# A change to a kernel

A Trainium2 kernel in raw Bass. Each change is traced through the code before it is run; then its result is given, and at the end why.

## The inputs

From the reference program:

~~~python
kernel_name = 'mk_hybrid_d1_jaxref_r8_f1d7cb'
~~~

The reference program's inputs, by name, type and shape:

~~~text
L0_attn_a_hidden_states: float32 [1, 2048, 256]
L0_attn_a_Wq: float32 [256, 384]
L0_attn_a_Wk: float32 [256, 384]
L0_attn_a_Wv: float32 [256, 384]
L0_attn_a_Wa: float32 [256, 6]
L0_attn_a_Wb: float32 [256, 6]
L0_attn_a_Wg: float32 [256, 384]
L0_attn_a_Wo: float32 [384, 256]
L0_attn_a_conv_q: float32 [384, 4]
L0_attn_a_conv_k: float32 [384, 4]
L0_attn_a_conv_v: float32 [384, 4]
L0_attn_a_rms_w: float32 [64]
L0_attn_b_Wq: float32 [256, 256]
L0_attn_b_Wkv: float32 [256, 64]
L0_attn_b_Wk: float32 [64, 256]
L0_attn_b_Wv: float32 [64, 256]
L0_attn_b_Wo: float32 [256, 256]
L0_ffn_gate_up_proj: float32 [8, 352, 256]
L0_ffn_down_proj: float32 [8, 256, 176]
L0_ffn_router_w: float32 [8, 256]
~~~

## The kernel

This version passes the check below. Parts that the changes do not touch are left out, as marked.

~~~python
from contextlib import ExitStack
import numpy as np
import concourse.bass as bass
from concourse import mybir
P = 128
F32 = mybir.dt.float32
F32R = mybir.dt.float32r
BF16 = mybir.dt.bfloat16
I32 = mybir.dt.int32
U32 = mybir.dt.uint32
ALU = mybir.AluOpType
ACT = mybir.ActivationFunctionType
AX = mybir.AxisListType
T, D = 2048, 256
KD = D // P
CH = 512
NCH = T // CH
TPC = CH // P
PAD = 4
EPS = 1e-5
HA, HV, TAPS = 6, 64, 4
# ... lines 22 to 25 left out
SLOT_TILES = 23
HB, HD = 16, 16
LAT = 64
PERSIST = 16
WIN = PERSIST + 2 * P
HG = HB // 2
STK = 3 * HD
# ... lines 33 to 35 left out
def now(it, k=1, n=1):
    return (it + 1) * n + k
def before(it, k=1, n=1):
    return it * n + k
def build(nc, t, out):
    ctx = ExitStack()
    with ctx:
        def sb(name, shape, dt=F32):
            return ctx.enter_context(nc.sbuf_tensor(name, shape, dt))
        def sem(name):
            return ctx.enter_context(nc.semaphore(name))
        early_sems = []
        def early_sem(name):
            early_sems.append(nc.alloc_semaphore(name=name))
            return early_sems[-1]
        x = sb("x_tok", [P, T // P * D])
        xTh = sb("xTh", [P, KD, PAD + T], F32R)
        xTl = sb("xTl", [P, KD, PAD + T], F32R)
        xn = sb("xn", [P, T // P, D])
        stats = sb("stats", [P, TPC, 6])
        meanvar = sb("meanvar", [P, TPC, 2])
        rstd = sb("rstd", [P, TPC])
        vareps = sb("vareps", [P, TPC])
        minus_half = sb("minus_half", [P, 32])
        ident = sb("ident_sb", [P, P])
        bank = [ctx.enter_context(nc.psum_tensor(f"bank{i}", [P, 2, CH], F32)) for i in range(4)]
# ... lines 62 to 65 left out
        def xcols(it, t0=0, n=TPC):
            return x[:, bass.ds(it * (TPC * D) + t0 * D, n * D)]
        class Tail:
            def __init__(self, ph, base=0):
# ... lines 70 to 112 left out
        def tail_pe(pe, tl, it):
            pe.wait_ge(tl.xn_ready, now(it + tl.turn0, TPC, TPC))
            for k in range(KD):
                for i in range(TPC):
                    last = pe.transpose(psY[:, k, i * P:(i + 1) * P], xn[:, it * TPC + i, k * P:(k + 1) * P], ident[:])
# ... lines 118 to 178 left out
        recurrence(nc, ctx, rec_ctx, rec_wts, x, xn, xTh, xTl, yT, psY, bank, tl, credit, tail_stats_dve, tail_xn_dve, tail_split_dve,
                   tail_pool, tail_pe, tail_act, early_sem, ident, minus_half, m)
        nc.clear_and_free_semaphores(early_sems)
        nc.all_engine_barrier()
        ffn_sems = {}
# ... lines 184 to 191 stand in the diff
def recurrence_weights(nc, ctx, prep, t, sem):
    def sb(name, shape, dt=F32):
        return ctx.enter_context(nc.sbuf_tensor(name, shape, dt))
# ... lines 195 to 197 left out
    woh, wol = sb("woh", [P, GT, D], F32R), sb("wol", [P, GT, D], F32R)
# ... lines 199 to 205 left out
    def pb(name, shape, dt=F32):
        return prep.enter_context(nc.sbuf_tensor(name, shape, dt))
# ... lines 208 to 229 left out
    def load(sp):
        for dst, src in loads:
            sp.dma_start(dst, src).then_inc(a_in, 16)
# ... lines 233 to 245 left out
        for h, l, raw in ((wvh, wvl, wv_raw), (wabh, wabl, wab_raw)):
# ... lines 247 to 265 left out
        for h, l, raw in ((wgh, wgl, wg_raw), (woh, wol, wo_raw)):
# ... lines 267 to 270 left out
def recurrence(nc, octx, ctx, wts, x, xn, xTh, xTl, yT, psY, bank, tl, credit, tail_stats_dve, tail_xn_dve, tail_split_dve,
               tail_pool, tail_pe, tail_act, osem, ident, minus_half, m):
    wfh, wfl, wvh, wvl, wgh, wgl, woh, wol, wabh, wabl, sel, selr, headsum, convv, rmsw, sscale = wts
    with ctx:
        def sb(name, shape, dt=F32):
            return ctx.enter_context(nc.sbuf_tensor(name, shape, dt))
        sem = osem
# ... lines 278 to 328 left out
        ROUTED_AT = NCH // 2
        SENT_AHEAD = 12
        with nc.Block() as block:
            @block.tensor
            def _(pe):
                credit(pe, (vg_ready, NVG), (f_ready, 1), (ab_ready, 1), (beta_ready, 1), (alpha_ready, 1),
                       (ss_ready, 1), (rT_ready, 1), (rb_ready, 1), (tl.y_ready, 1), (tl.xT_ready, 1))
                def angles(it, u):
# ... lines 337 to 339 left out
                    for j in range(TAPS):
                        for k in range(KD):
                            cols = bass.ds(it * CH + PAD - TAPS + 1 + j, CH)
                            for wt, xx in ((wfh, xTh), (wfl, xTh), (wfh, xTl)):
                                last = pe.matmul(psV[:, u], wt[:, k, j, u * P:(u + 1) * P], xx[:, k, cols],
# ... lines 345 to 348 left out
                def project(it, dst, wh, wl, c0, c1):
                    n = 0
                    for k in range(KD):
                        cols = bass.ds(it * CH + PAD, CH)
                        for wt, xx in ((wh, xTh), (wl, xTh), (wh, xTl)):
                            last = pe.matmul(dst, wt[:, k, c0:c1], xx[:, k, cols],
# ... lines 355 to 522 left out
            def _(dve):
# ... lines 524 to 541 left out
                def taps(it, j):
                    for i in range(VT):
                        src = vraw[:, i, PAD - TAPS + 1 + j:PAD - TAPS + 1 + j + CH]
# ... lines 545 to 612 left out
                first = Routing(dve, m, 0, 0)
# ... lines 614 to 649 left out
class Routed:
    def __init__(self, nc, octx, t, sem):
        def sb(name, shape, dt=F32):
            return octx.enter_context(nc.sbuf_tensor("f_" + name, shape, dt))
# ... lines 654 to 665 left out
        self.both = sb("both", [P, NE, TH], BF16)
# ... lines 667 to 675 left out
        self.slots = sb("slots", [P, 2, 2, TH], U32)
# ... lines 677 to 681 left out
        self.small_in, self.w_in = sem("f_small_in"), sem("f_w_in")
        self.prep, self.filled = sem("f_prep"), sem("f_filled")
        self.lg_ready, self.pre_ready = sem("f_lg"), sem("f_pre")
        self.route, self.ex_done = sem("f_route"), sem("f_ex")
        self.sent = [sem("f_sent0"), sem("f_sent1")]
        self.y_out = [sem(f"f_y_out{i}") for i in range(YB)]
        self.got = [sem(f"f_got{i}") for i in range(GB)]
        self.mix_done, self.x_new = sem("f_mix"), sem("f_xnew")
        self.st_done, self.mv_done, self.ve_done, self.rstd_done = sem("f_st"), sem("f_mv"), sem("f_ve"), sem("f_rstd")
        self.xn_done, self.xT_done, self.xh_done, self.xl_done = sem("f_xn"), sem("f_xT"), sem("f_xh"), sem("f_xl")
    def load(self, sp, t):
        sp.dma_start(self.r_raw[:], t["wr"].rearrange("(k p) m -> p k m", p=P)).then_inc(self.small_in, 16)
        sp.dma_start(self.t_raw[:], t["tri"]).then_inc(self.small_in, 16)
        sp.dma_start(self.lower[:], t["lower"].broadcast_to([P, NE * NE])).then_inc(self.small_in, 16)
        sp.dma_start(self.tile_index[:], t["tile"]).then_inc(self.small_in, 16)
        for k in range(KD):
            sp.dma_start(self.gu[:, k], t["wgu"][k * P:(k + 1) * P]).then_inc(self.w_in, 16)
        sp.wait_ge(self.prep, 1)
        for h in range(2):
            sp.dma_start(self.xs[h].rearrange("(t p) d -> p t d", p=P),
                         self.zero[:].unsqueeze(1).broadcast_to([P, SLOT_TILES, D])).then_inc(self.filled, 16)
# ... lines 703 to 706 left out
    def prepare(self, dve):
        dve.wait_ge(self.small_in, 64)
        dve.tensor_copy(self.wr[:, :, 0], self.r_raw[:]).then_inc(self.prep, 1)
# ... lines 710 to 717 stand in the diff
NTH = T // P // 2
NU = 2 * NTH
NG = 2 * SLOT_TILES
TAKEN, RANKED, COPIED, EXPERTS_KNOWN, SLOTS_KNOWN, DIFF_KNOWN, SHARED = 2, 10, 12, 19, 29, 32, 35
def routed(turn, h, n):
    return (2 * turn + h) * SHARED + n
def tile_no(turn, j):
    return turn * NG + j
def unit_no(turn, c):
    return turn * NU + c
def uses(n, i, ring):
    return (n - 1 - i) // ring + 1 if n > i else 0
def pe_logits(pe, m, xTh, xTl, h, dst):
    for i in range(NTH):
        cols = slice((h * NTH + i) * P, (h * NTH + i + 1) * P)
        for k in range(KD):
            pe.matmul(dst[:, i * 2 * NE:(i + 1) * 2 * NE], xTh[:, k, cols], m.wr[:, k].rearrange("p a e -> p (a e)"),
                      start=k == 0, stop=True, skip_group_check=True)
            mm = pe.matmul(dst[:, i * 2 * NE:i * 2 * NE + NE], xTl[:, k, cols], m.wr[:, k, 0],
                           start=False, stop=True, skip_group_check=True)
    mm.then_inc(m.lg_ready, 1)
def pe_ranks(pe, m, turn, h, dst):
    pe.wait_ge(m.route, routed(turn, h, RANKED))
    chosen = m.both[:].rearrange("p e i -> p (e i)")
    pe.matmul(dst[:, 0:NE * NTH], m.tri[:], chosen, start=True, stop=True)
    pe.matmul(dst[:, NE * NTH:2 * NE * NTH], m.ones[:], chosen, start=True, stop=True).then_inc(m.pre_ready, 1)
class Routing:
    def __init__(self, dve, m, turn, h):
        self.dve, self.m, self.turn, self.h, self.n = dve, m, turn, h, 0
# ... lines 747 to 750 left out
    def take(self, src):
        dve, m = self.dve, self.m
        parts = src[:, 0:2 * NTH * NE].rearrange("p (t a e) -> p t a e", a=2, e=NE)
        dve.wait_ge(m.lg_ready, 2 * self.turn + self.h + 1)
        self.step(dve.tensor_copy(m.L[:], parts[:, :, 0]))
        self.step(dve.tensor_tensor(m.L[:], m.L[:], parts[:, :, 1], ALU.add))
        assert self.n == TAKEN
    def compare_equal(self):
        dve, m = self.dve, self.m
        by_e = m.L[:].unsqueeze(3).broadcast_to([P, NTH, NE, NE])
        by_j = m.L[:].unsqueeze(2).broadcast_to([P, NTH, NE, NE])
        low = m.lower[:].unsqueeze(1).broadcast_to([P, NTH, NE * NE])
        self.step(dve.tensor_tensor(m.cmp1[:].rearrange("p t (e j) -> p t e j", e=NE), by_j, by_e, ALU.is_ge))
        self.step(dve.tensor_tensor(m.cmp1[:], m.cmp1[:], low, ALU.mult))
    def compare(self):
        dve, m = self.dve, self.m
        by_e = m.L[:].unsqueeze(3).broadcast_to([P, NTH, NE, NE])
        by_j = m.L[:].unsqueeze(2).broadcast_to([P, NTH, NE, NE])
        self.step(dve.tensor_tensor(m.cmp2[:].rearrange("p t (e j) -> p t e j", e=NE), by_j, by_e, ALU.is_gt))
        self.step(dve.tensor_tensor(m.cmp1[:], m.cmp1[:], m.cmp2[:], ALU.max))
    def choose(self):
        dve, m = self.dve, self.m
        by_expert = m.rank[:].rearrange("p t e -> p e t")
        self.step(dve.tensor_reduce(m.rank[:], m.cmp1[:].rearrange("p t (e j) -> p t e j", e=NE), AX.X, ALU.add))
        self.step(dve.tensor_scalar(m.both[:], by_expert, 1.5, None, ALU.is_lt))
        self.step(dve.tensor_scalar(m.pick[:, 0], by_expert, 0.0, None, ALU.is_equal))
        self.step(dve.tensor_scalar(m.pick[:, 1], by_expert, 1.0, None, ALU.is_equal))
        assert self.n == RANKED
    def take_counts(self, src):
        dve, m = self.dve, self.m
        dve.wait_ge(m.pre_ready, 2 * self.turn + self.h + 1)
        self.step(dve.tensor_copy(m.pre[:], src[:, 0:NE * NTH]))
        self.step(dve.tensor_copy(m.tot[:], src[:, NE * NTH:2 * NE * NTH]))
        assert self.n == COPIED
    def experts(self):
        dve, m = self.dve, self.m
        self.step(dve.tensor_reduce(m.cnt[:], m.tot[:].rearrange("p (e i) -> p e i", e=NE), AX.X, ALU.add))
        self.step(dve.tensor_scalar(m.tiles_e[:], m.cnt[:], P / 2 - 0.5, 1.0 / P, ALU.add, ALU.mult))
        self.step(dve.tensor_scalar(m.tiles_e[:], m.tiles_e[:], MAGIC, -MAGIC, ALU.add, ALU.add))
        self.step(dve.tensor_tensor_scan(m.ends[:], m.ones8[:, 0:NE], m.tiles_e[:], 0.0, ALU.mult, ALU.add))
        self.step(dve.tensor_tensor(m.past[:], m.tile_index[:].unsqueeze(2).broadcast_to([1, SLOT_TILES, NE]),
                                    m.ends[0:1].unsqueeze(1).broadcast_to([1, SLOT_TILES, NE]), ALU.is_ge))
        self.step(dve.tensor_reduce(m.eidf[:], m.past[:], AX.X, ALU.add))
        self.step(dve.tensor_scalar(m.eid[:, self.h], m.eidf[:], NE - 1.0, 2.0 * FH, ALU.min, ALU.mult))
        assert self.n == EXPERTS_KNOWN
    def slots(self):
# ... lines 797 to 809 left out
    def difference(self):
        dve, m = self.dve, self.m
        self.step(dve.tensor_tensor(m.prod[:], m.pick[:], m.L[:].rearrange("p i e -> p e i").unsqueeze(1)
                                    .broadcast_to([P, 2, NE, NTH]), ALU.mult))
        self.step(dve.tensor_reduce(m.lv[:], m.prod[:].rearrange("p c e i -> p c i e"), AX.X, ALU.add))
        self.step(dve.tensor_tensor(m.diff[:, self.h], m.lv[:, 1], m.lv[:, 0], ALU.subtract))
        assert self.n == DIFF_KNOWN
# ... lines 817 to 828 left out
def pool_scatter(pool, m, xn, turn, h, i, c):
    if i == 0 and c == 0:
        pool.wait_ge(m.filled, 32)
        pool.wait_ge(m.route, routed(turn, h, SLOTS_KNOWN))
    pool.indirect_dma_start(m.xs[h], bass.IndirectOffsetOnAxis(m.slots[:, h, c, i:i + 1], 0), xn[:, h * NTH + i], None)\
        .then_inc(m.sent[h], 16)
def pool_gather(pool, m, back, turn, c):
    h, i, n = c // NTH, c % NTH, unit_no(turn, c)
    if i == 0:
        for r in range(YB):
            pool.wait_ge(m.y_out[r], 16 * uses(tile_no(turn, (h + 1) * SLOT_TILES), r, YB))
    if n >= GB:
        pool.wait_ge(m.x_new, n - GB + 1)
    for e in range(2):
        pool.indirect_dma_start(back[:, n % GB, e], None, m.ys[h],
                                bass.IndirectOffsetOnAxis(m.slots[:, h, e, i:i + 1], 0)).then_inc(m.got[n % GB], 16)
def pool_deviation(pool, m, vareps, meanvar, rstd, minus_half, c):
    pool.wait_ge(m.mv_done, c + 1)
    pool.tensor_scalar(vareps[:, 0:1], meanvar[:, 0, 1:2], EPS, None, ALU.add).then_inc(m.ve_done, 1)
    pool.wait_ge(m.ve_done, c + 1)
    pool.wait_ge(m.xn_done, c)
    pool.tensor_tensor(rstd[:, 0:1], vareps[:, 0:1], minus_half[:, 0:1], ALU.pow).then_inc(m.rstd_done, 1)
def dve_mix(dve, m, back, xblk, turn, c):
    n = unit_no(turn, c)
    dve.wait_ge(m.got[n % GB], 32 * (n // GB + 1))
    dve.scalar_tensor_tensor(xblk(c), back[:, n % GB, 0], m.share[:, 0, c:c + 1], xblk(c), ALU.mult, ALU.add)\
       .then_inc(m.mix_done, 1)
    dve.wait_ge(m.mix_done, n + 1)
    dve.scalar_tensor_tensor(xblk(c), back[:, n % GB, 1], m.share[:, 1, c:c + 1], xblk(c), ALU.mult, ALU.add)\
       .then_inc(m.x_new, 1)
def dve_unit_stats(dve, m, stats, meanvar, xblk, c):
    dve.wait_ge(m.x_new, c + 1)
    dve.bn_stats(stats[:, 0, :], xblk(c)).then_inc(m.st_done, 1)
    dve.wait_ge(m.st_done, c + 1)
    if c > 0:
        dve.wait_ge(m.rstd_done, c)
    dve.bn_aggr(meanvar[:, 0, :], stats[:, 0, :]).then_inc(m.mv_done, 1)
def dve_unit_norm(dve, m, xn, meanvar, rstd, xblk, c):
    dve.wait_ge(m.rstd_done, c + 1)
    dve.tensor_scalar(xn[:, c], xblk(c), meanvar[:, 0, 0:1], rstd[:, 0:1], ALU.subtract, ALU.mult).then_inc(m.xn_done, 1)
def pe_unit_transposed(pe, m, xn, ident, psZ, c, users=1):
    pe.wait_ge(m.xn_done, c + 1)
    if c >= users:
        pe.wait_ge(m.xl_done, c - users + 1)
    for k in range(KD):
        mm = pe.transpose(psZ[:, k * P:(k + 1) * P], xn[:, c, k * P:(k + 1) * P], ident[:])
    mm.then_inc(m.xT_done, 1)
def act_unit_high(act, m, xTh, psZ, c):
    act.wait_ge(m.xT_done, c + 1)
    act.activation(xTh[:, :, c * P:(c + 1) * P], psZ[:, 0:D].rearrange("p (k c) -> p k c", k=KD), ACT.Copy).then_inc(m.xh_done, 1)
def dve_unit_low(dve, m, xTh, xTl, psZ, c):
    dve.wait_ge(m.xh_done, c + 1)
    dve.tensor_tensor(xTl[:, :, c * P:(c + 1) * P], psZ[:, 0:D].rearrange("p (k c) -> p k c", k=KD),
                      xTh[:, :, c * P:(c + 1) * P].bitcast(F32), ALU.subtract).then_inc(m.xl_done, 1)
def experts(nc, m, back, x, xn, xTh, xTl, stats, meanvar, vareps, rstd, minus_half, bank, osem, sems, ident, last,
# ... lines 884 to 889 left out
    ctx = ExitStack()
    def sem(name):
        if name not in sems:
            sems[name] = osem("f_" + name)
        return sems[name]
    with ctx:
        def sb(name, shape, dt=F32):
            return ctx.enter_context(nc.sbuf_tensor(f"f{turn + 1}_{name}", shape, dt))
# ... lines 898 to 905 left out
            at.raw_in(sb("raw", [P, 1152]))
# ... lines 907 to 925 left out
        with nc.Block() as block:
            @block.sync
            def _(sp):
                def load(j):
                    g = tiles(j)
                    sp.wait_ge(m.sent[j // NT], 256 * (turn + 1))
                    if g >= XB:
                        sp.wait_ge(tx_done, g - XB + 1)
                    sp.dma_start(xin[:, g % XB], m.xs[j // NT][j % NT * P:(j % NT + 1) * P]).then_inc(x_in[g % XB], 16)
# ... lines 935 to 1075 left out
            def _(dve):
# ... lines 1077 to 1088 left out
                first, second = Routing(dve, m, turn, 0), Routing(dve, m, turn, 1)
# ... lines 1090 to 1168 left out
def expert_inputs(a):
    gup = np.asarray(a["L0_ffn_gate_up_proj"])
    lower = (np.arange(NE)[None, :] < np.arange(NE)[:, None]).astype(np.float32).reshape(1, -1)
    return {
        "wgu": gup.transpose(2, 0, 1).reshape(D, NE * 2 * FH),
        "wd": np.concatenate([np.asarray(a["L0_ffn_down_proj"]).transpose(2, 0, 1),
                              np.zeros((FH, NE, 2 * FH - D), np.float32)], 2).reshape(FH, NE * 2 * FH),
        "wr": np.asarray(a["L0_ffn_router_w"]).T,
        "lower": lower,
# ... lines 1178 to 1184 stand in the diff
    SLOTS = HB // 2
    NQUAD = SLOTS // 2
    HV1 = HD + 1
    CG = 32
    SCALE = HD ** -0.5
    LEAD = 2
    ctx = ExitStack()
# ... lines 1192 to 1210 stand in the diff
        VP = sb("VP", [P, NQUAD, 4 * CG])
        OT = sb("OT", [P, NQUAD * P])
        prob = sb("prob", [P, 2, 2, 2 * 2 * P])
        pp = sb("pp", [P, 2 * P])
        m = sb("m", [P, 2, SLOTS])
        mp = sb("mp", [P, 2, SLOTS])
        nm = sb("nm", [P, 2, HB])
        nmT = sb("nmT", [HB, 2, P], F32R)
# ... lines 1219 to 1241 stand in the diff
        k_ready, kh_done, kl_done = sem("b_k"), sem("b_kh"), sem("b_kl")
        v_ready, v_done = sem("b_v"), sem("b_vdone")
        q_in, k_in = [sem("b_q_in0"), sem("b_q_in1")], [sem("b_k_in0"), sem("b_k_in1")]
# ... lines 1245 to 1255 left out
        xn_done, xT_ready, xh_done, xl_done = sem("b_xn"), sem("b_xT"), sem("b_xh"), sem("b_xl")
        def quad(n, u):
            return NQUAD * n + u
        def halves(n):
            return 96 * (n // 2 + 1)
        def ring(n):
            return slice((n % RING) * P, (n % RING + 1) * P)
        def ring2(hc):
            return slice((2 * hc % RING) * P, (2 * hc % RING + 2) * P)
        def xblk(b):
# ... lines 1266 to 1285 stand in the diff
                        sp.wait_ge(q_pads, 2)
                    if hc >= 3:
                        sp.wait_ge(t_ready, quad(2 * hc - 5, NQUAD))
                    for half in range(2):
                        for blk, src in enumerate((qh, ql, qh)):
                            rows = slice(64 * half + HD * blk, 64 * half + HD * blk + HD)
                            sp.dma_start(QS[rows, :, ring2(hc)].bitcast(F32),
                                         src[64 * half:64 * half + 64].bitcast(F32)).then_inc(q_in[hc % 2], 16)
                def stack_k(hc):
                    sp.wait_ge(kl_done, hc + 1)
                    if hc == 0:
                        sp.wait_ge(k_pads, 2)
                    if hc >= 3:
                        sp.wait_ge(t_ready, quad(2 * hc - 4, NQUAD))
                    for half in range(2):
                        for blk, src in enumerate((kh, kh, kl)):
                            rows = slice(64 * half + HD * blk, 64 * half + HD * blk + HD)
                            sp.dma_start(KS[rows, :, ring2(hc)].bitcast(F32),
                                         src[64 * half:64 * half + 64].bitcast(F32)).then_inc(k_in[hc % 2], 16)
                def max_rows(n):
                    sp.wait_ge(nmt_done, n + 1)
                    for half in range(2):
                        row = 64 * half + 3 * HD
                        sp.dma_start(QS[row:row + 1, :, ring(n)].bitcast(F32),
                                     nmT[half * SLOTS:(half + 1) * SLOTS, n % 2].bitcast(F32)).then_inc(nm_in[n % 2], 16)
# ... lines 1311 to 1314 left out
                for i in range(HB // 2):
                    c = i % 4 * CG
                    sp.dma_start(VP[i * PERSIST:(i + 1) * PERSIST, i // 4:NQUAD:2, c:c + HV1],
                                 V[0:PERSIST, 0].rearrange("p (g i) d -> p g i d", g=2)[:, :, i]).then_inc(vp_in, 16)
                for n in range(PERIODS):
                    if 0 <= n - 1 < NB:
                        max_rows(n - 1)
                    hc = n // 2 + 1
                    if hc < NHC and n % 2 == 0:
                        stack_q(hc)
# ... lines 1325 to 1333 stand in the diff
                    r = 64 * half
                    pool.tensor_copy(KP[r:r + STK, :, half * PERSIST:(half + 1) * PERSIST],
                                     KS[r:r + STK, :, 0:PERSIST]).then_inc(kp_done, 1)
                    for i in range(NQUAD):
                        c = (2 * i + half) * PERSIST
                        pool.tensor_copy(KPT[r:r + STK + 1].rearrange("p (g i) c -> p g i c", g=2)[:, :, i, c:c + PERSIST],
                                         KS[r:r + STK + 1].rearrange("p (g i) c -> p g i c", g=2)[:, :, i, 0:PERSIST])\
# ... lines 1341 to 1346 stand in the diff
                    pool.tensor_tensor(rstd[:, 0:1], vareps[:, 0:1], minus_half[:, 0:1], ALU.pow).then_inc(rstd_done, 1)
                def keep(b, u):
                    pool.wait_ge(e_done, quad(b, u + 1))
                    halves_of = prob[:, quad(b, u) % 2].rearrange("p h (i w k) -> p (h i) w k", i=2, w=2)
# ... lines 1351 to 1354 left out
                                       base=0, channel_multiplier=-1).then_inc(kept, 1)
                for n in range(PERIODS):
                    b = n - LEAD
# ... lines 1358 to 1365 stand in the diff
                    n = 0
                    for k in range(KD):
                        for w, xx in ((wh, xTh), (wl, xTh), (wh, xTl)):
# ... lines 1369 to 1372 left out
                def task(what, hc):
                    if what == "lat":
                        if hc == 0:
                            pe.wait_ge(wl_done, 1)
                        else:
# ... lines 1378 to 1383 stand in the diff
                            pe.wait_ge(wl_done, 2)
                        pe.wait_ge(latl_done, hc + 1)
                        if hc >= 2:
                            pe.wait_ge(nmt_done, 2 * hc - 2)
                        for g in range(KD):
                            mm = project(psJ[:, g * 2 * P:(g + 1) * 2 * P], "bq", g * P, (g + 1) * P, hc)
                        mm.then_inc(q_ready, 1)
                    elif what == "k":
                        if hc == 0:
                            pe.wait_ge(wl_done, 3)
                        pe.wait_ge(ql_done, hc + 1)
                        if 2 * hc - 2 >= 4:
                            pe.wait_ge(xl_done, 2 * hc - 5)
                        for g in range(KD):
                            for n, (w, z) in enumerate(((wh, lath), (wl, lath), (wh, latl))):
# ... lines 1399 to 1401 left out
                    else:
                        if hc == 0:
                            pe.wait_ge(wl_done, 4)
# ... lines 1405 to 1412 left out
                def scores(n, u):
# ... lines 1414 to 1426 left out
                    for i in range(2):
                        for half in range(2):
                            rows = slice(64 * half, 64 * half + STK)
# ... lines 1430 to 1453 left out
                def transposed(b, u):
# ... lines 1455 to 1461 left out
                    for i in range(2):
                        for w in range(2):
                            if b == 0 and w == 0:
                                continue
                            for half in range(2):
                                rows = slice(64 * half, 64 * half + 64)
# ... lines 1468 to 1494 left out
                def values(b, u):
# ... lines 1496 to 1498 left out
                    for w in range(2):
                        if b == 0 and w == 0:
                            continue
                        for i in range(2):
                            for half in range(2):
                                j = 2 * i + half
                                c = (2 * i + w) * P
                                mm = pe.matmul(psO[CG * j:CG * j + HV1, u * P:(u + 1) * P], V[:, (b - 1 + w) % RING, 4 * u + j],
                                               prob[:, quad(b, u) % 2, half, c:c + P],
                                               start=False, stop=True, skip_group_check=True)
# ... lines 1509 to 1515 stand in the diff
                    mm.then_inc(o_ready, 1)
                def max_transposed(n):
                    pe.wait_ge(nm_done, n + 1)
                    if n % 2 == 1 and n // 2 + 2 <= NHC - 1:
                        pe.wait_ge(latl_done, n // 2 + 3)
                    elif n % 2 == 0 and n // 2 + 1 <= NHC - 1:
                        pe.wait_ge(kl_done, n // 2 + 2)
                    elif n >= 4:
                        pe.wait_ge(xl_done, n - 3)
                    pe.transpose(psJ[0:HB, 0:P], nm[:, n % 2], ident[:]).then_inc(mt_ready, 1)
# ... lines 1526 to 1532 left out
                def project_out(b):
                    pe.wait_ge(ol_done, b + 1)
                    if b == 0:
                        pe.wait_ge(wl_done, 5)
# ... lines 1537 to 1542 left out
                def tail_transposed(b):
                    pe.wait_ge(xn_done, b + 1)
# ... lines 1545 to 1549 left out
                    for k in range(KD):
                        mm = pe.transpose(psJ[:, k * P:(k + 1) * P], xn[:, b, k * P:(k + 1) * P], ident[:])
                    mm.then_inc(xT_ready, 1)
                for what in ("lat", "q", "k", "v"):
                    task(what, 0)
                pe.wait_ge(masks_done, 3)
                for n in range(PERIODS):
                    b = n - LEAD
                    for u in range(NSTEP):
                        if n < NB:
                            if u < NQUAD:
                                scores(n, u)
# ... lines 1562 to 1571 stand in the diff
                            values(b, u - 2)
                        if u == 0 and 0 <= b - 1 < NB:
                            values(b - 1, NQUAD - 1)
# ... lines 1575 to 1580 left out
                        if (n, u) in PROJ:
                            task(*PROJ[n, u])
                        if u == 1 and 0 <= n - 1 < NB:
                            max_transposed(n - 1)
                        if u == 3 and 0 <= n - 3 < NB:
# ... lines 1586 to 1591 stand in the diff
                    if what == "lat":
                        act.wait_ge(lat_ready, hc + 1)
                        if hc > 0:
                            act.wait_ge(v_ready, hc)
                        act.activation(lath[:], psJ[0:LAT, 0:2 * P], ACT.Copy).then_inc(lath_done, 1)
                    elif what == "q":
# ... lines 1598 to 1600 left out
                        act.activation(qh[:].rearrange("p k c -> p (k c)"), psJ, ACT.Copy).then_inc(qh_done, 1)
                    elif what == "k":
# ... lines 1603 to 1605 left out
                        act.activation(kh[:].rearrange("p k c -> p (k c)"), psJ, ACT.Copy).then_inc(kh_done, 1)
                    else:
                        act.wait_ge(v_ready, hc + 1)
                        if hc == 0:
                            act.wait_ge(v_ones, 1)
                        if hc >= 3:
                            act.wait_ge(pv_done, quad(2 * hc - 4, NQUAD))
# ... lines 1613 to 1626 left out
                def expo_persist(b):
                    act.wait_ge(tp_ready, b)
                    act.wait_ge(vp_done, b)
                    act.activation(pp[:], psT[:, 0, 0:2 * P], ACT.Exp, scale=SCALE).then_inc(ep_done, 1)
                def values_out(b):
                    act.wait_ge(pv_done, quad(b, NQUAD))
                    if b > 0:
                        act.wait_ge(o_ready, b)
                    act.activation(OT[:], psO, ACT.Copy).then_inc(ot_done, 1)
                def max_out(n):
# ... lines 1637 to 1639 left out
                    act.activation(nmT[:, n % 2], psJ[0:HB, 0:P], ACT.Copy).then_inc(nmt_done, 1)
                def out_high(b):
                    act.wait_ge(oT_ready, b + 1)
                    if b > 0:
                        act.wait_ge(y_ready, b)
                    act.activation(oTh[:].rearrange("p k c -> p (k c)"), psY[:, 0:D], ACT.Copy).then_inc(oh_done, 1)
                def tail_high(b):
# ... lines 1647 to 1655 stand in the diff
                for n in range(PERIODS):
                    b = n - LEAD
                    for u in range(NSTEP):
# ... lines 1659 to 1665 left out
                        if (n, u) in PROJ:
                            task(*PROJ[n, u])
                        if u == 1 and 0 <= n - 1 < NB:
                            max_out(n - 1)
                        if u == 3 and 0 <= n - 3 < NB:
# ... lines 1671 to 1676 stand in the diff
                    if what == "lat":
                        dve.wait_ge(lath_done, hc + 1)
                        dve.tensor_tensor(latl[:], psJ[0:LAT, 0:2 * P], lath[:].bitcast(F32), ALU.subtract).then_inc(latl_done, 1)
                    elif what == "q":
                        dve.wait_ge(qh_done, hc + 1)
                        dve.tensor_tensor(ql[:].rearrange("p k c -> p (k c)"), psJ,
                                          qh[:].rearrange("p k c -> p (k c)").bitcast(F32), ALU.subtract).then_inc(ql_done, 1)
                    elif what == "k":
                        dve.wait_ge(kh_done, hc + 1)
                        dve.tensor_tensor(kl[:].rearrange("p k c -> p (k c)"), psJ,
                                          kh[:].rearrange("p k c -> p (k c)").bitcast(F32), ALU.subtract).then_inc(kl_done, 1)
# ... lines 1688 to 1717 left out
                def out_low(b):
                    dve.wait_ge(oh_done, b + 1)
                    dve.tensor_tensor(oTl[:].rearrange("p k c -> p (k c)"), psY[:, 0:D],
                                      oTh[:].rearrange("p k c -> p (k c)").bitcast(F32), ALU.subtract).then_inc(ol_done, 1)
                def add_and_stats(b):
                    dve.wait_ge(y_ready, b + 1)
                    dve.tensor_tensor(xblk(b), psY[:, D:2 * D], xblk(b), ALU.add).then_inc(x_new, 1)
                    dve.wait_ge(x_new, b + 1)
                    dve.bn_stats(stats[:, 0, :], xblk(b)).then_inc(st_done, 1)
# ... lines 1727 to 1729 left out
                    dve.bn_aggr(meanvar[:, 0, :], stats[:, 0, :]).then_inc(mv_done, 1)
                def tail_norm(b):
# ... lines 1732 to 1734 left out
                    dve.tensor_scalar(xn[:, b, :], xblk(b), meanvar[:, 0, 0:1], rstd[:, 0:1], ALU.subtract, ALU.mult)\
                       .then_inc(xn_done, 1)
                def tail_low(b):
# ... lines 1738 to 1760 stand in the diff
                        if n < NB:
                            if u < NQUAD:
                                maxima(n, u)
                            else:
# ... lines 1765 to 1770 stand in the diff
                            if 0 <= n - 3 < NB:
                                normalize(n - 3)
                            if 0 <= n - 4 < NB:
                                tail_norm(n - 4)
                        if u == 3 and 0 <= n - 4 < NB:
# ... lines 1776 to 1781 stand in the diff
    mask = np.stack([np.where(r > c, 0.0, MASKED), np.where(r <= c, 0.0, MASKED)], 1)
    order = np.arange(D).reshape(D // 64, 4, HD).transpose(0, 2, 1).reshape(-1)
    heads = [g_ * 8 + half * 4 + j for j in range(4) for g_ in range(2) for half in range(2)]
    byslot = np.concatenate([np.arange(h * HD, (h + 1) * HD) for h in heads])
    return {"bq": g("Wq")[:, order], "bkv": g("Wkv"), "bk": g("Wk")[:, order], "bv": g("Wv")[:, byslot],
            "bo": g("Wo")[byslot],
            "bmask": mask.astype(np.float32), "blater": (c > r).astype(np.int32)}
def kernel(**inputs):
# ... lines 1790 to 1793 left out
    t = {n[3:]: nc.dram_tensor(n, v.shape, mybir.dt.from_np(v.dtype), kind="ExternalInput").ap()
# ... lines 1795 to 1799 left out
~~~

## The check

Each version is built for the chip and then run in the instruction-level simulator with its race detector on. The run must end, and the outputs must be finite and agree with the reference within bounds. A version can fail by a data race, a semaphore race, a deadlock, NaN or inf, wrong values, a read of memory that it has not written, or a refusal by the build. The simulator fills memory that was never written with NaN and refuses most reads of bytes that still belong to an earlier tile.

## Change 1, to the kernel above

~~~diff
--- before.py
+++ after.py
@@ -184,8 +184,10 @@
         stored = sem("stored")
         back = sb("back", [P, GB, 2, D])
         common = (x, xn, xTh, xTl, stats, meanvar, vareps, rstd, minus_half, bank, sem)
-        experts(nc, m, back, *common, ffn_sems, ident, last=False)
-        attention(nc, t, m, *common, ident)
+        with ExitStack() as at_ctx:
+            at = AttentionConstants(nc, at_ctx, t, sem)
+            experts(nc, m, back, *common, ffn_sems, ident, last=False, at=at)
+            attention(nc, at, m, back, *common, ident)
         experts(nc, m, back, *common, ffn_sems, ident, last=True, out=out, stored=stored)
 def heads_of_tile(u):
     return [p // 32 if u == 0 else 4 + (p % 64) // 32 for p in range(P)]
@@ -710,8 +712,8 @@
         dve.tensor_copy(self.tri[:], self.t_raw[:])
         dve.wait_ge(self.prep, 4)
         dve.tensor_tensor(self.wr[:, :, 1], self.r_raw[:], self.wr[:, :, 0].bitcast(F32), ALU.subtract)
-HOIST = (True, False)
-SPREAD_COMBINE = False
+HOIST = (True, True)
+SPREAD_COMBINE = True
 RANKS_AT, SHARES_AT = 3, 8
 WEIGHT_STEPS = (9, 10, 11, 12, 15)
 YB, GB = 3, 3
@@ -1178,7 +1180,61 @@
         "tri": np.triu(np.ones((P, P), np.float32), 1),
         "tile": np.arange(SLOT_TILES, dtype=np.float32).reshape(1, -1),
     }
-def attention(nc, t, routing, x, xn, xTh, xTl, stats, meanvar, vareps, rstd, minus_half, bank, sem, ident):
+class AttentionConstants:
+    names = ("bkv", "bq", "bk", "bv", "bo")
+    def __init__(self, nc, ctx, t, osem):
+        def sb(name, shape, dt=F32):
+            return ctx.enter_context(nc.sbuf_tensor("b_" + name, shape, dt))
+        def sem(name):
+            return osem("b_" + name)
+        shapes = {"bkv": [P, KD, LAT], "bq": [P, KD, D], "bk": [LAT, D], "bv": [LAT, D], "bo": [P, KD, D]}
+        self.src = t
+        self.wh = {n: sb(n + "h", shapes[n], F32R) for n in self.names}
+        self.wl = {n: sb(n + "l", shapes[n], F32R) for n in self.names}
+        self.maskf = sb("maskf", [P, 2, P])
+        self.maskT = sb("maskT", [P, 2, P], BF16)
+        self.eye = sb("eye", [P, P], BF16)
+        self.eye8 = sb("eye8", [P, HB // 2, PERSIST], BF16)
+        self.later = sb("later", [P, P], I32)
+        self.QS, self.KS = sb("QS", [P, HB // 2, 6 * P], F32R), sb("KS", [P, HB // 2, 6 * P], F32R)
+        self.w_in = {n: sem("in_" + n) for n in self.names}
+        self.mask_in, self.wh_done, self.wl_done = sem("mask_in"), sem("wh"), sem("wl")
+        self.q_pads, self.k_pads, self.masks_done = sem("q_pads"), sem("k_pads"), sem("masks")
+    def raw_in(self, flat):
+        self.raw = {"bkv": flat[:, 0:128].rearrange("p (k c) -> p k c", k=KD),
+                    "bq": flat[:, 128:640].rearrange("p (k c) -> p k c", k=KD),
+                    "bk": flat[0:LAT, 640:896], "bv": flat[0:LAT, 896:1152],
+                    "bo": flat[:, 128:640].rearrange("p (k c) -> p k c", k=KD)}
+    def load(self, sp):
+        for n in self.names[:-1]:
+            src = self.src[n].rearrange("(k p) m -> p k m", p=P) if n in ("bq", "bkv") else self.src[n]
+            sp.dma_start(self.raw[n], src).then_inc(self.w_in[n], 16)
+        sp.dma_start(self.maskf[:], self.src["bmask"]).then_inc(self.mask_in, 16)
+        sp.dma_start(self.later[:], self.src["blater"]).then_inc(self.mask_in, 16)
+    def load_last(self, sp):
+        sp.wait_ge(self.wl_done, 2)
+        sp.dma_start(self.raw["bo"], self.src["bo"].rearrange("(k p) m -> p k m", p=P)).then_inc(self.w_in["bo"], 16)
+    def weight_high(self, act, i):
+        n = self.names[i]
+        act.wait_ge(self.w_in[n], 16)
+        act.activation(self.wh[n][:], self.raw[n], ACT.Copy).then_inc(self.wh_done, 1)
+    def weight_low(self, dve, i):
+        n = self.names[i]
+        dve.wait_ge(self.wh_done, i + 1)
+        dve.tensor_tensor(self.wl[n][:], self.raw[n], self.wh[n][:].bitcast(F32), ALU.subtract).then_inc(self.wl_done, 1)
+    def constants(self, dve, ident):
+        dve.wait_ge(self.mask_in, 32)
+        dve.tensor_copy(self.maskT[:], self.maskf[:]).then_inc(self.masks_done, 1)
+        dve.tensor_copy(self.eye[:], ident[:]).then_inc(self.masks_done, 1)
+        dve.tensor_copy(self.eye8[:], ident[:, 0:PERSIST].unsqueeze(1).broadcast_to([P, HB // 2, PERSIST])).then_inc(self.masks_done, 1)
+    def pads(self, pool):
+        for rows in (slice(32, 64), slice(96, 128)):
+            pool.memset(self.KS[rows].bitcast(F32), 1.0).then_inc(self.k_pads, 1)
+        for rows in (slice(32, 64), slice(96, 128)):
+            pool.memset(self.QS[rows].bitcast(F32), 0.0).then_inc(self.q_pads, 1)
+        pool.wait_ge(self.k_pads, 2)
+        pool.wait_ge(self.q_pads, 2)
+def attention(nc, at, routing, back, x, xn, xTh, xTl, stats, meanvar, vareps, rstd, minus_half, bank, sem, ident):
     NB = T // P
     NHC = NB // 2
     RING = 6
@@ -1192,19 +1248,11 @@
     with ctx:
         def sb(name, shape, dt=F32):
             return ctx.enter_context(nc.sbuf_tensor("b_" + name, shape, dt))
-        shapes = {"bkv": [P, KD, LAT], "bq": [P, KD, D], "bk": [LAT, D], "bv": [LAT, D], "bo": [P, KD, D]}
-        wh = {n: sb(n + "h", shapes[n], F32R) for n in shapes}
-        wl = {n: sb(n + "l", shapes[n], F32R) for n in shapes}
-        maskf = sb("maskf", [P, 2, P])
-        maskT = sb("maskT", [P, 2, P], BF16)
-        eye = sb("eye", [P, P], BF16)
-        eye8 = sb("eye8", [P, HB // 2, PERSIST], BF16)
-        later = sb("later", [P, P], I32)
+        wh, wl, maskT, eye, eye8, later, QS, KS = at.wh, at.wl, at.maskT, at.eye, at.eye8, at.later, at.QS, at.KS
+        wl_done, masks_done, q_pads, k_pads = at.wl_done, at.masks_done, at.q_pads, at.k_pads
         lath, latl = sb("lath", [LAT, 2 * P], F32R), sb("latl", [LAT, 2 * P], F32R)
         qh, ql = sb("qh", [P, KD, 2 * P], F32R), sb("ql", [P, KD, 2 * P], F32R)
         kh, kl = sb("kh", [P, KD, 2 * P], F32R), sb("kl", [P, KD, 2 * P], F32R)
-        QS = sb("QS", [P, SLOTS, RING * P], F32R)
-        KS = sb("KS", [P, SLOTS, RING * P], F32R)
         KP = sb("KP", [P, SLOTS, 2 * PERSIST], F32R)
         KPT = sb("KPT", [P, SLOTS, P], F32R)
         V = sb("V", [P, RING, HB, HV1])
@@ -1219,23 +1267,13 @@
         rinv = sb("rinv", [P, HB])
         on = sb("on", [P, D])
         oTh, oTl = sb("oTh", [P, KD, P], F32R), sb("oTl", [P, KD, P], F32R)
-        flat = prob[:].rearrange("p a b c -> p (a b c)")
-        raw = {"bkv": flat[:, 0:128].rearrange("p (k c) -> p k c", k=KD),
-               "bq": flat[:, 128:640].rearrange("p (k c) -> p k c", k=KD),
-               "bk": flat[0:LAT, 640:896], "bv": flat[0:LAT, 896:1152],
-               "bo": flat[:, 1152:1664].rearrange("p (k c) -> p k c", k=KD)}
         psS, psT = bank[0], bank[1]
         psO, psJ = bank[2][:, 0], bank[2][:, 1]
         psY, psX = bank[3][:, 0], bank[3][:, 1]
         own_s = psS[:].rearrange("p h (i w k) -> p h i w k", i=2, w=2)
         own_t = psT[:].rearrange("p h (i w k) -> p h i w k", i=2, w=2)
         o_heads = psX.rearrange("p (h s) -> p h s", s=CG)
-        w_in = {n: sem("b_in_" + n) for n in shapes}
-        mask_in = sem("b_mask_in")
-        wh_done, wl_done = sem("b_wh"), sem("b_wl")
-        q_pads, k_pads = sem("b_q_pads"), sem("b_k_pads")
         v_ones, kp_zero, vp_zero = sem("b_v_ones"), sem("b_kp_zero"), sem("b_vp_zero")
-        masks_done = sem("b_masks")
         kp_done, vp_in = sem("b_kp"), sem("b_vp_in")
         lat_ready, lath_done, latl_done = sem("b_lat"), sem("b_lath"), sem("b_latl")
         q_ready, qh_done, ql_done = sem("b_q"), sem("b_qh"), sem("b_ql")
@@ -1266,20 +1304,27 @@
             return x[:, b * D:(b + 1) * D]
         NSTEP = NQUAD + 1
         PERIODS = NB + 4
+        ROUTED_AT = NTH + LEAD + 2
+        SEND = {}
+        for i in range(NTH):
+            for c in range(2):
+                period, place = divmod(2 * i + c, 3)
+                SEND.setdefault((ROUTED_AT + 2 + period, (0, 0, 2)[place]), []).append((i, c))
         PROJ = {}
         for hc in range(1, NHC):
             PROJ[2 * hc - 2, 0] = ("lat", hc)
             PROJ[2 * hc - 2, 2] = ("q", hc)
             PROJ[2 * hc - 2, 4] = ("k", hc)
             PROJ[2 * hc - 1, 2] = ("v", hc)
+        def step_of(s):
+            return s // NSTEP, s % NSTEP
+        UNIT = {step_of(2 + i): NTH + i for i in range(NTH)}
+        UNIT_NORM = {step_of(3 + i): NTH + i for i in range(NTH)}
+        UNIT_TURNED = {step_of(4 + i): NTH + i for i in range(NTH)}
+        UNIT_LOW = {step_of(5 + i): NTH + i for i in range(NTH)}
         with nc.Block() as block:
             @block.sync
             def _(sp):
-                for n in shapes:
-                    sp.dma_start(raw[n], t[n].rearrange("(k p) m -> p k m", p=P) if n in ("bq", "bkv", "bo") else t[n])\
-                      .then_inc(w_in[n], 16)
-                sp.dma_start(maskf[:], t["bmask"]).then_inc(mask_in, 16)
-                sp.dma_start(later[:], t["blater"]).then_inc(mask_in, 16)
                 def stack_q(hc):
                     sp.wait_ge(ql_done, hc + 1)
                     if hc == 0:
@@ -1325,9 +1370,11 @@
                         stack_k(hc)
             @block.gpsimd
             def _(pool):
-                pool.memset(QS[32:64].bitcast(F32), 0.0).then_inc(q_pads, 1)
-                pool.memset(KS[32:64].bitcast(F32), 1.0).then_inc(k_pads, 1)
-                pool.memset(KS[96:128].bitcast(F32), 1.0).then_inc(k_pads, 1)
+                pool.memset(V[:], 1.0).then_inc(v_ones, 1)
+                for c in range(NTH, NTH + GB - 1):
+                    pool_gather(pool, routing, back, 0, c)
+                pool.memset(KP[:].bitcast(F32), 0.0).then_inc(kp_zero, 1)
+                pool.memset(KPT[:].bitcast(F32), 0.0).then_inc(kp_zero, 1)
                 pool.wait_ge(k_in[0], 96)
                 pool.wait_ge(kp_zero, 2)
                 for half in range(2):
@@ -1341,6 +1388,8 @@
                             .then_inc(kp_done, 1)
                 def rstd_of(b):
                     pool.wait_ge(mv_done, b + 1)
+                    if b == 0:
+                        pool.wait_ge(routing.xn_done, NU)
                     pool.tensor_scalar(vareps[:, 0:1], meanvar[:, 0, 1:2], EPS, None, ALU.add).then_inc(ve_done, 1)
                     pool.wait_ge(ve_done, b + 1)
                     pool.wait_ge(xn_done, b)
@@ -1358,8 +1407,15 @@
                     for u in range(NSTEP):
                         if 0 <= b < NB and u >= 1:
                             keep(b, u - 1)
+                        for i, c in SEND.get((n, u), ()):
+                            pool_scatter(pool, routing, xn, 1, 0, i, c)
                         if u == 1 and 0 <= n - 4 < NB:
                             rstd_of(n - 4)
+                        if (n, u) in UNIT:
+                            c = UNIT[n, u]
+                            if c + GB - 1 < NU:
+                                pool_gather(pool, routing, back, 0, c + GB - 1)
+                            pool_deviation(pool, routing, vareps, meanvar, rstd, minus_half, c)
             @block.tensor
             def _(pe):
                 def project(dst, name, c0, c1, hc):
@@ -1378,6 +1434,8 @@
                             pe.wait_ge(v_done, hc)
                         if 2 * hc - 2 >= 5:
                             pe.wait_ge(xl_done, 2 * hc - 6)
+                        if hc == NHC // 2:
+                            pe.wait_ge(routing.xl_done, NU)
                         project(psJ[0:LAT, 0:2 * P], "bkv", 0, LAT, hc).then_inc(lat_ready, 1)
                     elif what == "q":
                         if hc == 0:
@@ -1509,7 +1567,9 @@
                     mm.then_inc(pv_done, 1)
                 def values_back(b):
                     pe.wait_ge(ot_done, b + 1)
-                    if b > 0:
+                    if b == 0:
+                        pe.wait_ge(routing.xl_done, NU)
+                    else:
                         pe.wait_ge(on_done, b)
                     for u in range(NQUAD):
                         mm = pe.transpose(psX[:, u * P:(u + 1) * P], OT[:, u * P:(u + 1) * P], ident[:])
@@ -1562,10 +1622,19 @@
                             elif n >= 1:
                                 scores_persist(n)
                         if 0 <= b < NB:
+                            if (n, u) == (ROUTED_AT, 1):
+                                pe.wait_ge(routing.route, routed(1, 0, TAKEN))
+                            if (n, u) == (ROUTED_AT + 1, 1):
+                                pe.wait_ge(routing.route, routed(1, 0, COPIED))
                             if u > 0:
                                 transposed(b, u - 1)
                             elif b >= 1:
                                 transposed_persist(b)
+                            if (n, u) == (ROUTED_AT, 0):
+                                pe.wait_ge(xl_done, NTH)
+                                pe_logits(pe, routing, xTh, xTl, 0, psT[:, 1])
+                            if (n, u) == (ROUTED_AT + 1, 0):
+                                pe_ranks(pe, routing, 1, 0, psT[:, 1])
                         if u == 1 and 0 <= b < NB:
                             values_persist(b)
                         if u >= 2 and 0 <= b < NB:
@@ -1586,6 +1655,9 @@
                             out_transposed(n - 3)
                         if u == 3 and 0 <= n - 4 < NB:
                             tail_transposed(n - 4)
+                        if (n, u) in UNIT_TURNED:
+                            c = UNIT_TURNED[n, u]
+                            pe_unit_transposed(pe, routing, xn, ident, bank[3][:, c % 2], c, users=2)
             @block.scalar
             def _(act):
                 def task(what, hc):
@@ -1647,9 +1719,6 @@
                     act.wait_ge(xT_ready, b + 1)
                     act.activation(xTh[:, :, b * P:(b + 1) * P], psJ[:, 0:D].rearrange("p (k c) -> p k c", k=KD), ACT.Copy)\
                        .then_inc(xh_done, 1)
-                for i, n in enumerate(shapes):
-                    act.wait_ge(w_in[n], 16)
-                    act.activation(wh[n][:], raw[n], ACT.Copy).then_inc(wh_done, 1)
                 for what in ("lat", "q", "k", "v"):
                     task(what, 0)
                 act.wait_ge(wl_done, 5)
@@ -1671,6 +1740,9 @@
                             out_high(n - 3)
                         if u == 3 and 0 <= n - 4 < NB:
                             tail_high(n - 4)
+                        if (n, u) in UNIT_TURNED:
+                            c = UNIT_TURNED[n, u]
+                            act_unit_high(act, routing, xTh, bank[3][:, c % 2], c)
             @block.vector
             def _(dve):
                 def task(what, hc):
@@ -1738,23 +1810,13 @@
                     dve.wait_ge(xh_done, b + 1)
                     dve.tensor_tensor(xTl[:, :, b * P:(b + 1) * P], psJ[:, 0:D].rearrange("p (k c) -> p k c", k=KD),
                                       xTh[:, :, b * P:(b + 1) * P].bitcast(F32), ALU.subtract).then_inc(xl_done, 1)
-                dve.memset(QS[96:128].bitcast(F32), 0.0).then_inc(q_pads, 1)
-                for i, n in enumerate(shapes):
-                    dve.wait_ge(wh_done, i + 1)
-                    dve.tensor_tensor(wl[n][:], raw[n], wh[n][:].bitcast(F32), ALU.subtract).then_inc(wl_done, 1)
-                    if n == "bq":
-                        task("lat", 0)
-                task("q", 0)
-                task("k", 0)
-                dve.memset(V[:], 1.0).then_inc(v_ones, 1)
-                dve.memset(KP[:].bitcast(F32), 0.0).then_inc(kp_zero, 1)
-                dve.memset(KPT[:].bitcast(F32), 0.0).then_inc(kp_zero, 1)
+                for what in ("lat", "q", "k"):
+                    task(what, 0)
+                for r in range(YB):
+                    dve.wait_ge(routing.y_out[r], 16 * uses(tile_no(0, NG), r, YB))
                 dve.memset(VP[:], 0.0).then_inc(vp_zero, 1)
                 dve.memset(pp[:], 0.0).then_inc(pp_zero, 1)
-                dve.wait_ge(mask_in, 32)
-                dve.tensor_copy(maskT[:], maskf[:]).then_inc(masks_done, 1)
-                dve.tensor_copy(eye[:], ident[:]).then_inc(masks_done, 1)
-                dve.tensor_copy(eye8[:], ident[:, 0:PERSIST].unsqueeze(1).broadcast_to([P, HB // 2, PERSIST])).then_inc(masks_done, 1)
+                first = Routing(dve, routing, 1, 0)
                 for n in range(PERIODS):
                     b = n - LEAD
                     for u in range(NSTEP):
@@ -1765,6 +1827,20 @@
                                 maxima_persist(n)
                         if (n, u) in PROJ:
                             task(*PROJ[n, u])
+                        if (n, u) == (ROUTED_AT, 0):
+                            first.take(psT[:, 1])
+                        if (n, u) == (ROUTED_AT, 1):
+                            first.compare_equal()
+                        if (n, u) == (ROUTED_AT, 3):
+                            first.compare()
+                        if (n, u) == (ROUTED_AT + 1, 0):
+                            first.take_counts(psT[:, 1])
+                        if (n, u) == (ROUTED_AT + 1, 1):
+                            first.experts()
+                        if (n, u) == (ROUTED_AT + 1, 3):
+                            first.slots()
+                        if (n, u) == (ROUTED_AT + 2, 0):
+                            first.difference()
                         if u == 1 and 0 <= n - 4 < NB:
                             add_and_stats(n - 4)
                         if u == 2:
@@ -1776,6 +1852,16 @@
                             tail_low(n - 4)
                         if u == 4 and 0 <= n - 3 < NB:
                             out_low(n - 3)
+                        if (n, u) == (ROUTED_AT, 4):
+                            first.choose()
+                        if (n, u) in UNIT_LOW:
+                            c = UNIT_LOW[n, u]
+                            dve_unit_low(dve, routing, xTh, xTl, bank[3][:, c % 2], c)
+                        if (n, u) in UNIT_NORM:
+                            dve_unit_norm(dve, routing, xn, meanvar, rstd, xblk, UNIT_NORM[n, u])
+                        if (n, u) in UNIT:
+                            dve_mix(dve, routing, back, xblk, 0, UNIT[n, u])
+                            dve_unit_stats(dve, routing, stats, meanvar, xblk, UNIT[n, u])
 def attention_inputs(a):
     g = lambda n: np.asarray(a["L0_attn_b_" + n])
     r, c = np.arange(P)[:, None], np.arange(P)[None, :]
~~~

### Trace

1. Hunks in order.
 - Driver: `AttentionConstants` is opened before the first `experts`. `back` is passed to `attention`.
 - Flags: `HOIST=(True, True)`, `SPREAD_COMBINE=True`.
 - New class: split weights, masks, QS, KS and their semaphores. `raw` is a 1152-column view.
 - `attention`: its local copies, raw view and semaphores go; ROUTED_AT, SEND and the UNIT maps arrive.
 - Sync: loads removed.
 - Pool: memsets of V, KP and KPT, gathers, scatters, `pool_deviation`.
 - PE: logits and ranks in `psT[:, 1]`, unit transposes in bank[3].
 - ACT: `act_unit_high`.
 - DVE: y_out waits, Routing steps, unit mix, stats, norm and low.

2. Raw view. bkv takes columns 0:128, bq 128:640, bk 640:896, bv 896:1152, which fits 1152. bo reuses 128:640. Does bo land while bq is read? `load_last` waits `wl_done` 2. The second low pass comes after `wh_done` 2 and reads bq itself, so both readers have finished.

3. Pads. Rows 32:64 and 96:128 of KS get 1.0 and of QS get 0. The counts are 2 and 2, matching `sp.wait_ge(q_pads, 2)` and `k_pads, 2`. Stacked rows reach 48 and 112, overwriting part of the pads after those waits. Row 48 of KS stays 1.0, as before. The calls to `pads`, `constants`, `weight_high` and `weight_low` lie in left-out `experts` lines; only `at.raw_in(...)` is printed there.

4. Removed waits. `wl_done` 5 on ACT stays; it used to protect the raw view in prob, which no longer holds raw data. `v_ones` is now incremented by Pool as its first instruction, and ACT's v task waits for it. `kp_zero` 2 is met by two Pool memsets ahead of Pool's own wait, so the cross-core concern of consecutive Pool instructions has a semaphore there.

5. Are y DMAs of the first `experts` still reading staging bytes that attention's buffers reuse? DVE waits `y_out` for all 46 tiles before `memset(VP)` and everything it writes later. Pool waits for them in `pool_gather(..., 8)`, where i is 0, before KP and KPT. The V memset and the lath, qh and kh writes come before any printed y_out wait. Whether they overlap a y buffer depends on left-out allocations 898 to 905. This stays open, without evidence for an overlap.

6. Gathers. With NTH=8 and GB=3, the prologue takes c=8 and 9, with x_new waits of 6 and 7. UNIT c=8 at (0,2) gathers c=10 and waits for 8, the count the first half gives. c=9 gathers 11 and waits for 9, which `dve_mix(8)` supplies. The last gather is c=15 in unit 13. Slot reuse is covered: x_new n-2 marks the second read of that slot. The got wait for c=8 is 32*3=96, from units 2, 5 and 8.

7. Unit schedule. NSTEP=5. UNIT covers steps 2 to 9, NORM 3 to 10, TURNED 4 to 11, LOW 5 to 12. On DVE, norm(c-1) comes before mix and stats of c, and `bn_aggr` c waits `st_done` c+1, so it does not overwrite a meanvar still needed by the norm. Pool read meanvar for c-1 before `rstd_done` c, which the aggregate waits for. The rstd rewrite waits `xn_done` c.

8. Could these form a cycle? DVE at step 3 waits rstd 9. Pool at step 2 needs mv 9, produced by DVE at step 2. Pool's earlier `k_in[0]` wait needs only DVE's initial k task and sync DMAs. PE at (0,4) needs xn_done 9, given at DVE step 3. PE's c=10 transpose at step 6 needs xl_done 9, given by DVE at step 5, whose maxima need scores PE issued at the start of step 5. The last trip: PE at step 11 transposes c=15, needs xl 14, given at step 10. No cycle.

9. Bank[3]. Units alternate the two 2 KiB halves, which are separate PSUM banks. A PE write to half c%2 waits for the low pass of c-2, and that pass followed ACT's read. ACT and DVE are ordered by `xh_done`. Attention's first psX use, `values_back(0)`, waits `routing.xl_done` 16, given at (2,2). The printed `out_transposed(n - 3)` comes at period 3 or later. The exact call site of `values_back` is left out, but it needs values of block 0, whose final quad is issued at (3,0), so DVE's (2,2) is reachable first.

10. xTh and xTl. Units write blocks 8 to 15. Early projections read blocks 0 to 7. The hc=4 projection reads blocks 8 and 9 and is guarded by `routing.xl_done, NU`; later hc follow on PE. Turn-0 expert work on those blocks finished in the preceding Block.

11. Shared statistics. The first `rstd_of(0)` waits `routing.xn_done` 16 before touching vareps and rstd. DVE's attention statistics start at (4,1), after unit norm 15 at (2,0), whose rstd wait covers Pool's meanvar read.

12. Routing at period 12. Logits use attention xTh blocks 0 to 7, waiting `xl_done` 8, given by tail_low(7) at (11,3). They go to `psT[:, 1]`, 128 columns, while the persistent transposes use `psT[:, 0]`. Does ACT still read half 1 for the previous quad? The protecting wait would be in `transposed_persist`, left out; the same exp consumption frees half 0 for it, so it is expected to cover both. Next, `transposed(10, 0)` waits route 72, incremented by the two takes. Ranks at (13,0) wait route 80, from choose at (12,4). (13,1) waits 82, from take_counts at (13,0). Each DVE step needs scores, logits or ranks already issued by PE.

13. Routing counts. experts has 7 steps, 12 to 19, and difference ends at 32. `lg_ready` is awaited at 3 and `pre_ready` at 3, after two turn-0 increments each. The continuation at 33 to 35 lies in left-out turn-1 code; the recurrence already uses that shape for turn 0.

14. Scatters. There are 16 entries at periods 14 to 19, with PERIODS=20, all sent. sent[0] reaches 512, which `load` expects for turn 1. Slots are known at (13,3). Pool passed `rstd_of(9)` at period 13, which waited xn_done 9, so xn blocks 0 to 7 are written. `slots[:, 0]` is rewritten while turn-0 gathers use only `slots[:, 1]`, and those ended by period 2. Turn-0 reads of xs[0] belong to an ended Block, in which later loads waited `tx_done` for their tiles.

15. Space. The constants take 13312 bytes of weights, 2560 of masks and 49152 of QS and KS, 65024 in all. They now coexist with `experts`, whose total cannot be formed. A narrow risk remains.

16. The printed lines close every new ordering. The riskiest new accesses are early attention writes beside in-flight y stores, closed for VP and later DVE writes by the y_out waits, and bank[3] reuse, closed by `pe.wait_ge(routing.xl_done, NU)`. The open points depend on unseen allocation lines. The forecast is a pass.

Verdict before the run: it passes the check (chance of passing: 73 in 100).

### Result

The version failed with a data race.

~~~text
RaceCondition: Serialization hazard (Pool instruction with Q7 core 4 reading SBUF partitions 64-79 then Pool instruction with Q7 core 0 reading SBUF partitions 64-79): the earlier instruction completes at semaphore $132 >= 96 and engine Pool has only waited for $132 >= 64 when the current instruction issues; two Q7 cores both reading, or both writing, the same 16 SBUF partitions at the same time can corrupt data and hang the Pool engine (seen on trn2 hardware). Make the Pool engine wait for the earlier instruction's completion before it issues the current one.
Earlier instruction:
I-5282 :  PL DMACopy out=[dt.float32@back_set+1280:[[1536, 128], [1, 256]]] in=[dt.float32@ys1_set:[[256, 2944], [1, 256]], dt.uint32@f_slots_set+24:[[32, 128], [1, 1]], R[Pool_last_index_5280]] queue=qPoolDynamic mode=Copy oob_is_err=True cce_op=AluOpType.bypass single_packet=False ant_dge_precooked=False  update:S[f_got2]+=16
Current instruction:
I-5299 :  PL TensorCopy out=[dt.float32r@b_KP_set+16400:[[256, 48], [32, 8], [1, 16]]] in=[dt.float32r@b_KS_set+393216:[[6144, 48], [768, 8], [1, 16]]]  update:S[b_kp]++1
~~~

## Trying a fix

I-5282 is the second DMA of the prologue's `pool_gather` for c=8: `back` offset 1280 is slot 2, e=1, and `slots` offset 24 is h=1, e=1, i=0. It ends at `f_got2` 96 (units 2, 5, 8), but Pool knows only 64. Core 4 may still read partitions 64-79 when the KP copy with r=64 makes core 0 read them. The change's early gathers set this off; `kp_zero` orders only memsets. Pool must await c=8 at 96 and c=9 at `got[0]` 128 before the copies, and `v_ones` for the V memset's writes. The mirror slip follows: unit 8 at (0,2) gathers c=10 and computes over all partitions without awaiting those copies. They give 2*(1+4)=10 `kp_done` increments. Waits at both boundaries keep the early gathers.

~~~diff
--- before.py
+++ after.py
@@ -1378,4 +1378,7 @@
                 pool.wait_ge(k_in[0], 96)
                 pool.wait_ge(kp_zero, 2)
+                pool.wait_ge(v_ones, 1)
+                for c in range(NTH, NTH + GB - 1):
+                    pool.wait_ge(routing.got[c % GB], 32 * (c // GB + 1))
                 for half in range(2):
                     r = 64 * half
@@ -1387,4 +1390,5 @@
                                          KS[r:r + STK + 1].rearrange("p (g i) c -> p g i c", g=2)[:, :, i, 0:PERSIST])\
                             .then_inc(kp_done, 1)
+                pool.wait_ge(kp_done, 2 * (1 + NQUAD))
                 def rstd_of(b):
                     pool.wait_ge(mv_done, b + 1)
~~~

All awaited increments come from earlier Pool work, so the waits add no cycle: counts 96 and 128 match units 8 and 9, and 10 matches the copies. No gather into either slot is issued before Pool's waits on it. Shifted-start copies are then separated from full-partition work on both sides. No space is added. The remaining risk is a later fault hidden by this stop, in the period-12 routing, `psT[:, 1]`, the scatters or left-out lines. Chance of passing: 77 in 100.

The patched version passed the check.

The run confirms that the patch cures the reported fault, though the patched version was not run on a chip. The `kp_done` wait was not tested alone, and no message shows a fault between the copies and the later Pool work; the need for the `kp_done` wait is inferred from the rule. The `v_ones` wait likely adds nothing, since each core finishes V before the memsets that `kp_zero` covers. Pool gives up overlap of the copies with both neighbours. "No gather into either slot is issued before Pool's waits on it" is false: those of c=8 and 9 are; no further one is.

## Why change 1 failed

The deciding rule, two Q7 cores both reading, or both writing, the same 16 partitions, comes from the message; cores are counted from an operand's start partition. The Trainium skill's GPSIMD page supports the premise that consecutive Pool instructions do not hold the cores together. The hazard is real on trn2: on a chip the failing version can corrupt data or hang the Pool engine. Before the change, no gather preceded these copies in that Pool block.

The trace in hindsight. Step 4 went wrong. It closed with "the cross-core concern of consecutive Pool instructions has a semaphore there", but `kp_zero` covers only memsets. Step 6 checked the gathers only for `back` slots and counts. Neither set `pool_gather` beside `KS[r:r + STK, :, 0:PERSIST]` with `r = 64 * half`. The printed Pool list shows no wait on `got` between them.

Step 8's statement that the `k_in[0]` wait "needs only DVE's initial k task and sync DMAs" is too narrow. PE's projection and ACT's `kh_done` come first. No cycle follows from that.

Step 12 closed reuse of `psT[:, 1]` with "it is expected to cover both", which is no evidence; the patched version passed with that reuse in place. Step 16's "close every new ordering" was false: the order of the gathers and the copies was open in both directions. The recounts of route values, SEND periods, unit steps and the 65024 bytes hold.

To carry over. A wait on another semaphore covers it only if its count implies that completion; `kp_zero` says nothing of the gathers.
